# Second layer norm's normalise step moved between engines, and the opening statistics, loads and ones-fills of the attention pipeline reordered

A Trainium2 kernel in raw Bass, reviewed for correctness before it was run.

## The reference

~~~python
import numpy as np
import jax
import jax.numpy as jnp
def _softmax(x, axis=-1):
    return jax.nn.softmax(x, axis=axis)
def _gelu(x):
    return jax.nn.gelu(x, approximate=True)
def _silu(x):
    return jax.nn.silu(x)
def _sigmoid(x):
    return jax.nn.sigmoid(x)
def _layernorm(x, axis=-1, eps=1e-05):
    m = jnp.mean(x, axis=axis, keepdims=True)
    v = jnp.var(x, axis=axis, keepdims=True)
    return (x - m) / jnp.sqrt(v + eps)
def _scatter_add(tgt, idx, src, axis=0):
    return tgt.at[idx].add(src)
def _segment_sum(src, seg, n):
    return jax.ops.segment_sum(src, seg, n)
kernel_name = 'mk_adaln_d1_jaxref_r8_2d99ca'
def setup_inputs(seed: int=0):
    np.random.seed(seed)
    _w = jnp.asarray
    def _L0_attn_setup():
        import jax, jax.numpy as jnp
        import numpy as np
        B, S, D = (2, 256, 128)
        H = 16
        DK = 128
        DV = 128
        EPS = 1e-05
        key = jax.random.key(seed)
        k1, k2, k3, k4 = jax.random.split(key, 4)
        x = jax.random.normal(k1, (B, S, D), dtype=jnp.float32)
        Wq = jax.random.normal(k2, (DK, D), dtype=jnp.float32) * 0.02
        Wk = jax.random.normal(k3, (DK, D), dtype=jnp.float32) * 0.02
        Wv = jax.random.normal(k4, (DV, D), dtype=jnp.float32) * 0.02
        return {'x': x, 'Wq': Wq, 'Wk': Wk, 'Wv': Wv}
    _L0_attn_in = _L0_attn_setup()
    def _L0_ffn_setup():
        import jax, jax.numpy as jnp
        import numpy as np
        B, S, D, H, E, K = (2, 256, 128, 256, 8, 2)
        key = jax.random.key(seed)
        ks = jax.random.split(key, 8)
        s_in = 1.0 / np.sqrt(D)
        s_hid = 1.0 / np.sqrt(H)
        return {'x': jax.random.normal(ks[0], (B, S, D), dtype=jnp.float32), 'w1': jax.random.normal(ks[1], (E, D, H), dtype=jnp.float32) * s_in, 'b1': jax.random.normal(ks[2], (E, H), dtype=jnp.float32) * 0.01, 'w2': jax.random.normal(ks[3], (E, D, H), dtype=jnp.float32) * s_in, 'b2': jax.random.normal(ks[4], (E, H), dtype=jnp.float32) * 0.01, 'w3': jax.random.normal(ks[5], (E, H, D), dtype=jnp.float32) * s_hid, 'b3': jax.random.normal(ks[6], (E, D), dtype=jnp.float32) * 0.01, 'gate_w': jax.random.normal(ks[7], (D, E), dtype=jnp.float32) * s_in}
    _L0_ffn_in = _L0_ffn_setup()
    _L0_c = _w((lambda *s: np.random.randn(*s).astype(np.float32) * 0.05)(16, 128))
    _L0_wmod = _w((lambda *s: np.random.randn(*s).astype(np.float32) * 0.05)(128, 6 * 128) * 128 ** (-0.5))
    _d = {'L0_attn_x': _L0_attn_in['x'], 'L0_attn_Wq': _L0_attn_in['Wq'], 'L0_attn_Wk': _L0_attn_in['Wk'], 'L0_attn_Wv': _L0_attn_in['Wv'], 'L0_ffn_w1': _L0_ffn_in['w1'], 'L0_ffn_b1': _L0_ffn_in['b1'], 'L0_ffn_w2': _L0_ffn_in['w2'], 'L0_ffn_b2': _L0_ffn_in['b2'], 'L0_ffn_w3': _L0_ffn_in['w3'], 'L0_ffn_b3': _L0_ffn_in['b3'], 'L0_ffn_gate_w': _L0_ffn_in['gate_w'], 'L0_c': _L0_c, 'L0_wmod': _L0_wmod}
    _x0 = _d['L0_attn_x']
    _d['L0_attn_x'] = jax.random.normal(jax.random.fold_in(jax.random.key(seed), 1), (16, 512, 128), dtype=_x0.dtype)
    del _x0
    return _d
def reference(L0_attn_x, L0_attn_Wq, L0_attn_Wk, L0_attn_Wv, L0_ffn_w1, L0_ffn_b1, L0_ffn_w2, L0_ffn_b2, L0_ffn_w3, L0_ffn_b3, L0_ffn_gate_w, L0_c, L0_wmod):
    def _L0_attn_ref(x, Wq, Wk, Wv):
        import jax, jax.numpy as jnp
        import numpy as np
        B, S, D = (2, 256, 128)
        H = 16
        DK = 128
        DV = 128
        EPS = 1e-05
        b, s, d = x.shape
        dkh = DK // H
        dvh = DV // H
        Q = (x @ Wq.T).reshape(H, b, s, dkh)
        K = (x @ Wk.T).reshape(H, b, s, dkh)
        V = (x @ Wv.T).reshape(H, b, s, dvh)
        scores = jnp.einsum('hbqd,hbkd->hbqk', Q, K)
        atten = jax.nn.softmax(scores, axis=-1)
        out = jnp.einsum('hbqk,hbkd->hbqd', atten, V).reshape(b, s, -1)
        y = out + x
        mu = jnp.mean(y, axis=(1, 2), keepdims=True)
        var = jnp.var(y, axis=(1, 2), keepdims=True)
        return (y - mu) / jnp.sqrt(var + EPS)
    def _L0_ffn_ref(x, w1, b1, w2, b2, w3, b3, gate_w):
        import jax, jax.numpy as jnp
        import numpy as np
        B, S, D, H, E, K = (2, 256, 128, 256, 8, 2)
        logits = jnp.einsum('bsd,de->bse', x, gate_w)
        top_vals, top_idx = jax.lax.top_k(logits, K)
        gate_scores = jax.nn.softmax(top_vals, axis=-1)
        onehot = jax.nn.one_hot(top_idx, E, dtype=x.dtype)
        w_dense = jnp.einsum('bsk,bske->bse', gate_scores, onehot)
        h = jax.nn.silu(jnp.einsum('bsd,edh->ebsh', x, w1) + b1[:, None, None, :]) * (jnp.einsum('bsd,edh->ebsh', x, w2) + b2[:, None, None, :])
        expert_out = jnp.einsum('ebsh,ehd->ebsd', h, w3) + b3[:, None, None, :]
        return jnp.einsum('ebsd,bse->bsd', expert_out, w_dense)
    x = L0_attn_x
    mod = (_silu(L0_c) @ L0_wmod).reshape(L0_c.shape[0], 6, 1, -1)
    sa, ca, ga, sb, cb, gb = (mod[:, 0], mod[:, 1], mod[:, 2], mod[:, 3], mod[:, 4], mod[:, 5])
    ga = (2 * (ga >= 0) - 1) * jnp.maximum(jnp.abs(ga), 0.25)
    gb = (2 * (gb >= 0) - 1) * jnp.maximum(jnp.abs(gb), 0.25)
    h = _layernorm(x, axis=-1) * (1 + ca) + sa
    x = x + ga * _L0_attn_ref(h, L0_attn_Wq, L0_attn_Wk, L0_attn_Wv)
    h = _layernorm(x, axis=-1) * (1 + cb) + sb
    x = x + gb * _L0_ffn_ref(h, L0_ffn_w1, L0_ffn_b1, L0_ffn_w2, L0_ffn_b2, L0_ffn_w3, L0_ffn_b3, L0_ffn_gate_w)
    return x
_drawn_inputs = setup_inputs
def setup_inputs(seed=0):
    import zlib
    import numpy as np
    out = dict(_drawn_inputs(seed))
    spreads = {}
    factors = {'L0_attn_Wq': 8.0,
     'L0_attn_Wk': 8.0,
     'L0_attn_Wv': 8.0,
     'L0_ffn_b1': 50.381,
     'L0_ffn_b2': 53.035,
     'L0_ffn_b3': 30.673}
    for name, (base, spread) in spreads.items():
        noise = np.random.default_rng([zlib.crc32(name.encode()), seed]).standard_normal(out[name].shape)
        drawn = base * np.exp(spread * noise) if base else spread * noise
        out[name] = jnp.asarray(drawn.astype(out[name].dtype))
    for name, factor in factors.items():
        out[name] = (out[name] * factor).astype(out[name].dtype)
    return out
~~~

## The kernel before

This version passed the check below.

Parts that the change does not touch are left out, as marked.

~~~python
from contextlib import ExitStack
import numpy as np
import concourse.bass as bass
from concourse import mybir
F32 = mybir.dt.float32
BF16 = mybir.dt.bfloat16
F32R = mybir.dt.float32r
U32 = mybir.dt.uint32
I32 = mybir.dt.int32
ALU = mybir.AluOpType
ACT = mybir.ActivationFunctionType
AX_X = mybir.AxisListType.X
P = 128
NB, S, D = 16, 512, 128
HEADS, DK = 16, 8
G = D // DK
TOK = S // HEADS
PARTS = 3
SPREAD = 3
Q_SLOTS = ((0, 0, 0, 2), (1, 0, 1, 2), (2, 0, 0, 1), (2, 1, 0, 1))
K_SLOTS = ((0, 0, 0, 2), (1, 0, 0, 1), (1, 1, 0, 1), (2, 0, 1, 2))
ROWS = 6 * DK
HALF = 64
N8 = HEADS // 2
QUADS = 16
STEPS = 4 * QUADS
LAG = 12
LOADS = 2 * len(Q_SLOTS)
MOVES = 2
PAIR = 2 * TOK
MCOLS = 32
BUFS = 3
TT = S // P
E, HID = 8, 256
HC = HID // P
EPS = 1e-5
BLK = 512
BT = BLK // P
MARKS = (6, 13, NB)
UPTO = [(2 * S * f + E * (BLK - 1)) // BLK for f in MARKS]
FULL = -((E * (BLK - 1) - 2 * S * MARKS[1]) // BLK)
BLOCKS = [FULL, UPTO[2] - FULL]
DONE = [FULL + E, UPTO[1], UPTO[2]]
CAP = NB * S + BLK
SPARE = E * CAP
LEVELS = len(MARKS)
WIDE = D + 2
AT_W, AT_TOKEN = D, D + 1
IDLE_TOKEN = 2 * NB * S
IDLE = 16
IDLE_STEP = 2 * 2 * TT
RING = 7
Y_RING = 4
Y2_RING = 3
FIRST_SUM = 4
LAST_SUMS = MARKS[0]
# ... lines 57 to 60 left out
WCOPY = 4
TWO_ONES = 0x3F803F80
ROOT_GUESS = 0x5F3759DF
ROOT_STEPS = 3
DMA = 16
FRONT = ("x_turn", "q", "k", "v")
# ... lines 67 to 89 left out
MISC = misc_table()
# ... lines 91 to 98 left out
def build(nc, x, wqT, wkT, wvT, w1, b1T, w2, b2T, w3, b3, gate_w, cT, wmod, out):
    ctx = ExitStack()
    with ctx:
        def sb(name, shape, dt=F32):
            return ctx.enter_context(nc.sbuf_tensor(name, shape, dt))
        def sem(name):
            return ctx.enter_context(nc.semaphore(name))
        def dram(name, shape, dt=F32):
            return nc.dram_tensor(name, shape, dt, kind="Internal").ap()
# ... lines 108 to 188 left out
        coded = sb("coded", [P, 2, TT, E])
        best = sb("best", [P, 2, TT])
        pick = sb("pick", [P, 2, TT, E])
        hits = sb("hits", [P, TT, E])
        ahead = sb("ahead", [P, 2, TT, E])
        in_all = sb("in_all", [P, len(MARKS), E])
        placed = sb("placed", [P, 2, TT, E])
        pos = sb("pos", [P, TT, E])
        sums = [sb(f"sums{i}", [P, 2, TT, E // 2 >> i]) for i in range(2)]
        f_mean_neg = sb("f_mean_neg", [P, TT])
        y_mean_neg = sb("y_mean_neg", [P, 1])
        slot_f = sb("slot_f", [P, 2, TT])
        slot = sb("slot", [P, 2, TT], U32)
        root_i = sb("root_i", [P, TT], I32)
        root_t = sb("root_t", [P, TT])
        counts = sb("counts", [1, len(MARKS), E])
        n_i = sb("n_i", [1, 3, E], I32)
        rounded = sb("rounded", [1, 3, E])
        level = sb("level", [1, LEVELS + 1, E])
# ... lines 208 to 223 left out
        with ExitStack() as attention:
            def pair(i):
                Qt.append(attention.enter_context(nc.sbuf_tensor(f"Qt{i}", [P, N8, S], BF16)))
                Kt.append(attention.enter_context(nc.sbuf_tensor(f"Kt{i}", [P, N8, S], BF16)))
            pair(0)
            Vt = attention.enter_context(nc.sbuf_tensor("Vt", [P, 2, HEADS * 4, 2 * DK], F32))
            v_land = attention.enter_context(nc.sbuf_tensor("v_land", [P, HEADS * 4, DK], F32))
            o_sb = attention.enter_context(nc.sbuf_tensor("o_sb", [P, 2, S], F32))
            x_in = attention.enter_context(nc.sbuf_tensor("x_in", [P, TT, D], F32))
            x_norm = attention.enter_context(nc.sbuf_tensor("x_norm", [P, TT, D], F32))
            hT = attention.enter_context(nc.sbuf_tensor("hT", [P, S], F32))
            v_f = attention.enter_context(nc.sbuf_tensor("v_f", [P, TT, D], F32))
            q_f = attention.enter_context(nc.sbuf_tensor("q_f", [P, S], F32))
            k_f = attention.enter_context(nc.sbuf_tensor("k_f", [P, S], F32))
            q_rest = attention.enter_context(nc.sbuf_tensor("q_rest", [P, S], F32))
            k_rest = attention.enter_context(nc.sbuf_tensor("k_rest", [P, S], F32))
            q_parts = attention.enter_context(nc.sbuf_tensor("q_parts", [P, PARTS, S], BF16))
            k_parts = attention.enter_context(nc.sbuf_tensor("k_parts", [P, PARTS, S], BF16))
# ... lines 242 to 259 left out
        bank = [ctx.enter_context(nc.psum_tensor(f"bank{i}", [P, S], F32)) for i in range(8)]
# ... lines 261 to 351 left out
        s_score = sem("s_score")
        s_tied = sem("s_tied")
        s_coded = sem("s_coded")
        s_best = sem("s_best")
        s_pick = sem("s_pick")
        s_hits = sem("s_hits")
        s_ahead = sem("s_ahead")
        s_placed = sem("s_placed")
        s_sums = sem("s_sums")
        s_f_neg = sem("s_f_neg")
        s_y_neg = sem("s_y_neg")
        s_slot_f = sem("s_slot_f")
        s_slot = sem("s_slot")
        s_w_col = sem("s_w_col")
        s_scattered = [sem(f"s_scattered{i}") for i in range(2)]
        s_table = sem("s_table")
        s_idle_row = sem("s_idle_row")
        s_idle_filled = sem("s_idle_filled")
        s_idle = sem("s_idle")
# ... lines 371 to 401 left out
        N_CONST = 15
        TABLE = (25, 54)
        IDLE_KNOWN = 30
        N_BLOCKS = sum(BLOCKS)
# ... lines 406 to 415 left out
        def split(eng, src, rest, parts, done, k):
            eng.tensor_copy(parts[:, 0], src).then_inc(done[0], 1)
            eng.wait_ge(done[0], k + 1)
            eng.tensor_tensor(rest, src, parts[:, 0], ALU.subtract).then_inc(done[1], 1)
            wait_apart(eng, done[1], k + 1)
            eng.tensor_copy(parts[:, 1], rest).then_inc(done[2], 1)
            eng.wait_ge(done[2], k + 1)
            eng.tensor_tensor(parts[:, 2], rest, parts[:, 1], ALU.subtract).then_inc(done[3], 1)
        def set_ones(eng, buf, done):
            for first in (32, HALF + 32):
                eng.memset(Kt[buf][first:first + 32].rearrange("p n q -> p (n q)").bitcast(I32), TWO_ONES)\
                    .then_inc(done, 1)
        @block.sync
        def _(sp):
            sp.dma_start(x_in[:], x[0].rearrange("(t p) c -> p t c", p=P)).then_inc(s_x_in, DMA)
            sp.dma_start(c_sb[:], cT).then_inc(s_c, DMA)
            sp.dma_start(wmod_sb[:].rearrange("p j c -> p (j c)"), wmod).then_inc(s_wmod, DMA)
            for dst, src in (
                (wq_sb[:], wqT), (wk_sb[:], wkT), (wv_sb[:], wvT), (gw_sb[:], gate_w),
            ):
                sp.dma_start(dst, src).then_inc(s_w, DMA)
            for i in range(4):
                low = 1 if i == 0 else 0
                sp.dma_start(x_first[i][:, low:4].rearrange("p b t c -> p (b t) c"),
                             x[4 * i + low:4 * i + 4].rearrange("b (t p) c -> p (b t) c", p=P)).then_inc(s_x_first[i], DMA)
            def x_load(b):
                wait_apart(sp, s_x_norm, TT * b)
                sp.dma_start(x_in[:], x[b].rearrange("(t p) c -> p t c", p=P)).then_inc(s_x_in, DMA)
            def front_store(b, what):
                if what == "x_turn":
                    wait_apart(sp, s_misc_read, misc_index("x_turn", b) + 1)
                    sp.dma_start(h_dram[b], hT[:]).then_inc(s_h_stored, DMA)
                if what == "q":
                    sp.wait_ge(s_split_q[3], b + 1)
                    if b >= 2:
# ... lines 451 to 461 left out
                if what == "v":
                    sp.wait_ge(s_misc_read, misc_index("v", b) + 1)
                    sp.wait_ge(s_v_loaded, b * 4 * DMA)
                    sp.dma_start(v_dram.rearrange("(t p) c -> p t c", p=P), v_f[:]).then_inc(s_v_stored, DMA)
            def q_load(b):
                buf = b % BUFS
                if b >= BUFS:
                    sp.wait_ge(s_b, (b - BUFS + 1) * STEPS)
                elif b:
                    sp.wait_ge(s_x_stats, NB * TT)
                sp.wait_ge(s_q_stored, (b + 1) * PARTS * DMA)
                for group, i, part, count in Q_SLOTS:
                    for a in range(2):
                        row = HALF * a + group + SPREAD * DK * i
                        rows = slice(row, row + SPREAD * DK * count - group, SPREAD)
                        sp.dma_start(Qt[buf][rows].rearrange("r n q -> r (n q)"),
                                     q_dram[b % 2, part:part + count, :, N8 * a:N8 * a + N8]
                                     .rearrange("i d n g s -> (i d) (n g s)")).then_inc(s_q_landed[b % 2], DMA)
            def k_load(b):
# ... lines 481 to 483 left out
                else:
                    sp.wait_ge(s_clear_odd, 2 * b)
                sp.wait_ge(s_k_stored, (b + 1) * PARTS * DMA)
                for group, i, part, count in K_SLOTS:
# ... lines 488 to 531 left out
            def x2_store(b):
                wait_apart(sp, s_misc_read, misc_index("z_turn", b) + 1)
                sp.dma_start(x2_dram[b].rearrange("(t p) c -> p t c", p=P), x2_out[:]).then_inc(s_x2_stored, DMA)
            def mod_load(f):
                if f >= 2:
# ... lines 537 to 655 left out
                sp.wait_ge(s_split_q[(0, 2, 3)[i]], 1)
                sp.dma_start(q_dram[0, i].rearrange("d n g s -> g d n s"),
                             q_parts[:, i].rearrange("c (n s) -> c n s", s=TOK)).then_inc(s_q_stored, DMA)
            for i in range(PARTS):
                sp.wait_ge(s_split_k[(0, 2, 3)[i]], 1)
                sp.dma_start(k_dram[0, i].rearrange("d n g s -> g d n s"),
                             k_parts[:, i].rearrange("c (n s) -> c n s", s=TOK)).then_inc(s_k_stored, DMA)
            front_store(0, "x_turn")
            q_load(0)
            front_store(0, "v")
            v_load(0)
            x_load(2)
            front_store(1, "x_turn")
            front_store(1, "q")
            front_store(1, "k")
            front_store(1, "v")
            sp.wait_ge(s_mod_rows, 1)
            sp.dma_start(mod_dram, mod_rows[:].rearrange("b j c -> b (j c)")).then_inc(s_mod_stored, DMA)
            over_stages(sp, stage)
# ... lines 675 to 713 left out
        def _(pool):
# ... lines 715 to 737 left out
            def expert_bias():
                pool.wait_ge(s_bias_in, 3 * DMA)
                pool.wait_ge(s_expert_w, (2 + HC) * DMA)
                pool.tensor_copy(w3b_all[:, :, AT_B1:W3B], bias_sb[:].rearrange("p k e -> p e k")).then_inc(s_w3b, 1)
            def split_q(b):
                wait_apart(pool, s_misc_read, misc_index("q", b) + 1)
                if later(b):
                    wait_apart(pool, s_q_stored, b * PARTS * DMA)
                split(pool, q_f[:], q_rest[:], q_parts, s_split_q, b)
            def split_k(b):
                wait_apart(pool, s_misc_read, misc_index("k", b) + 1)
                if later(b):
# ... lines 750 to 757 left out
            def relay_v(b, par):
# ... lines 759 to 761 left out
                pool.tensor_copy(Vt[:, par, :, 0:DK], v_land[:]).then_inc(s_v_relaid, 1)
            def x_power(first, last):
                at = slice(TT * first, TT * last)
                pool.wait_ge(s_x_ve, x_group(first) + 1)
                pool.tensor_tensor(x_rstd[:, at], x_ve[:, at], neg_half[:, at], ALU.pow).then_inc(s_x_rstd, 1)
            def x_halves(first):
                at = slice(TT * first, NB * TT)
                even, odd = (x_stats[:, first:NB, :, 3 * k:3 * k + 3].rearrange("p b t c -> p (b t) c") for k in range(2))
                pool.wait_ge(s_x_stats, NB * TT)
                pool.tensor_tensor(x_mv[:, at, 0], even[:, :, 1], odd[:, :, 1], ALU.add).then_inc(s_x_halves, 1)
                pool.tensor_tensor(x_apart[:], even[:, :, 1], odd[:, :, 1], ALU.subtract).then_inc(s_x_halves, 1)
                pool.tensor_tensor(x_inner[:], even[:, :, 2], odd[:, :, 2], ALU.add).then_inc(s_x_halves, 1)
                pool.wait_ge(s_x_halves, 3)
                pool.tensor_scalar(x_mv[:, at, 0], x_mv[:, at, 0], 0.5, None, ALU.mult).then_inc(s_x_mv, (NB - first) * TT)
                pool.tensor_tensor(x_apart[:], x_apart[:], x_apart[:], ALU.mult).then_inc(s_x_halves, 1)
                pool.tensor_scalar(x_inner[:], x_inner[:], 1.0 / D, EPS, ALU.mult, ALU.add).then_inc(s_x_halves, 1)
                pool.wait_ge(s_x_halves, 5)
                pool.tensor_scalar(x_apart[:], x_apart[:], 0.25, None, ALU.mult).then_inc(s_x_halves, 1)
                pool.wait_ge(s_x_halves, 6)
                pool.tensor_tensor(x_ve[:, at], x_inner[:], x_apart[:], ALU.add).then_inc(s_x_ve, 1)
            def f_sums(f):
                pool.wait_ge(s_f_mv, TT * (f + 1))
                pool.tensor_scalar(f_ve[:], f_mv[:, :, 1], EPS, None, ALU.add).then_inc(s_f_ve, 1)
            def f_move(f):
                pool.tensor_scalar(f_mean_neg[:], f_mv[:, :, 0], -1.0, None, ALU.mult).then_inc(s_f_neg, 1)
                pool.wait_ge(s_f_neg, f + 1)
                pool.wait_ge(s_f_rstd, f + 1)
                if f:
                    pool.wait_ge(s_f_norm, TT * f)
                pool.tensor_tensor(f_shift[:], f_mean_neg[:], f_rstd[:], ALU.mult).then_inc(s_f_shift, 1)
            def y_move(b):
                pool.wait_ge(s_y_rstd, b + 1)
                if b:
                    pool.wait_ge(s_z, b)
                pool.tensor_tensor(y_scale[:], mod[:, 2, b:b + 1], y_rstd[:], ALU.mult).then_inc(s_y_scale, 1)
                pool.tensor_scalar(y_mean_neg[:], y_mean[:], -1.0, None, ALU.mult).then_inc(s_y_neg, 1)
                pool.wait_ge(s_y_scale, b + 1)
                pool.wait_ge(s_y_neg, b + 1)
                pool.tensor_tensor(y_shift[:], y_mean_neg[:], y_scale[:], ALU.mult).then_inc(s_y_shift, 1)
            def gap(f):
                pool.wait_ge(s_top, TT * (f + 1))
                if f:
                    pool.wait_ge(s_gap_exp, f)
                pool.tensor_tensor(top_gap[:], top[:, :, 0], top[:, :, 1], ALU.subtract).then_inc(s_gap, 1)
            def gap_one(f):
                pool.wait_ge(s_gap_exp, f + 1)
                if f:
                    pool.wait_ge(s_score, 3 * f)
                pool.tensor_scalar(gap_sum[:], gap_exp[:], 1.0, None, ALU.add).then_inc(s_score, 1)
            def second_score(f):
                pool.wait_ge(s_score, 3 * f + 2)
# ... lines 813 to 839 left out
            def y_normal(b):
# ... lines 841 to 845 left out
                if b:
                    pool.wait_ge(s_misc_full, misc_index("z_turn", b - 1) + 1)
                pool.tensor_scalar(z[:], y[:], y_mean[:], y_scale[:], ALU.subtract, ALU.mult).then_inc(s_z, 1)
            def add_h(b):
                pool.wait_ge(s_back, (b + 1) * 6 * DMA)
# ... lines 851 to 860 left out
            def front_power(f):
                pool.wait_ge(s_f_ve, f + 1)
                pool.tensor_tensor(f_rstd[:], f_ve[:], neg_half[:, 0:TT], ALU.pow).then_inc(s_f_rstd, 1)
            def front_rows(f):
                par = f % 2
                pool.wait_ge(s_f_norm, TT * (f + 1))
                pool.wait_ge(s_mod_all[par], (f // 2 + 1) * DMA)
                pool.tensor_tensor(f_scaled[:], f_norm[:], mod_all[:, par, 1].unsqueeze(1).broadcast_to([P, TT, D]),
                                   ALU.mult).then_inc(s_f_scaled, 1)
                pool.wait_ge(s_f_scaled, f + 1)
                if f >= 2:
                    pool.wait_ge(s_scattered[par], 2 * TT * (f // 2) * DMA)
# ... lines 873 to 917 left out
                pool.wait_ge(s_h_row, 2 * (f + 1))
                pool.wait_ge(s_token, 2 * (f + 1))
            def scatter(f, k):
                for t in range(TT):
                    pool.indirect_dma_start(rows_dram, bass.IndirectOffsetOnAxis(ap=slot[:, k, t:t + 1], axis=0),
                                            rows[:, f % 2, k, t], None).then_inc(s_scattered[f % 2], DMA)
            def stage(b, par):
                if has(b, 1, NB):
                    split_max(b - 1, 1)
                if has(b, 0, NB - 1):
                    relay_v(b, par)
                if has(b, 3, NB):
                    f_sums(b - 3)
                    front_power(b - 3)
                    f_move(b - 3)
                if has(b, 4, NB):
                    scatter(b - 4, 1)
                if has(b, 3, NB):
                    front_rows(b - 3)
                if has(b, 2, NB + 1):
                    add_h(b - 2)
                if has(b, 1, NB - 3):
                    split_q(b + 2)
                    split_k(b + 2)
                if b == 2:
                    idle_rows(3)
                if has(b, 0, NB - 1):
                    split_max(b, 0)
                if b == 0:
                    x_rows(3)
                if b == 1:
                    idle_rows(2)
                if b == 2:
                    expert_bias()
                if b == 0:
                    split_q(2)
                    split_k(2)
                    idle_rows(1)
                if has(b, 3, NB):
                    gap(b - 3)
# ... lines 958 to 967 left out
                if has(b, 3, NB):
# ... lines 969 to 971 left out
                    scatter(b - 3, 0)
            x_power(0, 1)
            pool.wait_ge(s_x_rstd, 1)
            set_ones(pool, 0, s_clear)
            pool.wait_ge(s_clear, 3)
            x_power(1, 2)
            x_power(2, 3)
            pool.memset(rows[:], 0.0).then_inc(s_idle_row, 1)
            idle_rows(0)
            pool.wait_ge(s_idle_row, 2)
            pool.wait_ge(s_x_stats, NB * TT)
            set_ones(pool, 1, s_clear_odd)
            set_ones(pool, 2, s_clear_odd)
            pool.wait_ge(s_clear_odd, 4)
            x_halves(3)
            x_power(3, NB)
            split_q(1)
            split_k(1)
            over_stages(pool, stage)
            def scatter_y(n):
                pool.wait_ge(s_y_row, n + 1)
                for t in range(BT):
                    pool.indirect_dma_start(y2_dram,
                                            bass.IndirectOffsetOnAxis(
                                                ap=row_in[n % RING][:, t, AT_TOKEN:AT_TOKEN + 1].bitcast(U32), axis=0),
                                            y_rows[n % Y_RING][:, t], None).then_inc(s_y_scattered[n % Y_RING], DMA)
            def piece(n):
                steps = {
# ... lines 1000 to 1009 left out
        def _(dve):
# ... lines 1011 to 1045 left out
            def aggregate(st, mv, k, s_st, s_mv):
                wait_apart(dve, s_st, TT * (k + 1))
                for t in range(TT):
                    dve.bn_aggr(mv[:, t], st[:, t]).then_inc(s_mv, 1)
            def front_stats(b):
                if b == 0:
                    dve.wait_ge(s_x_in, DMA)
# ... lines 1053 to 1055 left out
                for t in range(TT):
                    dve.bn_stats(x_stats[:, b, t], src[:, t]).then_inc(s_x_stats, 1)
            def front_sum(b):
                dve.wait_ge(s_x_stats, TT * (b + 1))
                for t in range(TT):
                    dve.bn_aggr(x_mv[:, TT * b + t], x_stats[:, b, t]).then_inc(s_x_mv, 1)
            def front_variance(first, last):
                at = slice(TT * first, TT * last)
                dve.wait_ge(s_x_mv, TT * last)
                dve.tensor_scalar(x_ve[:, at], x_mv[:, at, 1], EPS, None, ALU.add).then_inc(s_x_ve, 1)
            def front_shift(first, last):
                at = slice(TT * first, TT * last)
# ... lines 1068 to 1107 left out
            def end_mean(b):
# ... lines 1109 to 1112 left out
                dve.wait_ge(s_misc_read, misc_index("mean", b) + 1)
                dve.tensor_tensor(y_dev[:], y_mv[:, 0:1], y_mean[:], ALU.subtract).then_inc(s_y_dev, 1)
            def end_square(b):
                dve.wait_ge(s_y_dev, b + 1)
                dve.scalar_tensor_tensor(y_sq[:], y_dev[:], y_dev[:], y_mv[:, 1:2], ALU.mult, ALU.add).then_inc(s_y_sq, 1)
            def end_var(b):
                dve.wait_ge(s_misc_full, misc_index("var", b) + 1)
                dve.tensor_scalar(y_ve[:], misc[:, 0:1], EPS, None, ALU.add).then_inc(s_misc_read, 1)
                if b == NB - 1:
                    dve.wait_ge(s_misc_read, misc_index("var", b) + 1)
# ... lines 1123 to 1131 left out
            def end_x2(b):
                dve.wait_ge(s_misc_full, misc_index("z_turn", b) + 1)
                if later(b):
                    dve.wait_ge(s_x2_stored, b * DMA)
                    dve.wait_ge(s_f_norm, TT * b)
                dve.wait_ge(s_x_back, (b + 1) * DMA)
                dve.tensor_tensor(x2_out[:].rearrange("p t c -> p (t c)"), misc[:],
                                  x_back[:].rearrange("p t c -> p (t c)"), ALU.add).then_inc(s_misc_read, 1)
            def front_x2(f, tiles):
                dve.wait_ge(s_misc_read, misc_index("z_turn", f) + 1)
                for t in tiles:
                    dve.bn_stats(f_stats[:, t], x2_out[:, t]).then_inc(s_f_stats, 1)
            def front_sums(f):
                if f:
                    dve.wait_ge(s_f_norm, TT * f)
                aggregate(f_stats, f_mv, f, s_f_stats, s_f_mv)
                if f >= NB - 2:
                    dve.wait_ge(s_f_mv, TT * (f + 1))
                    dve.tensor_scalar(f_ve[:], f_mv[:, :, 1], EPS, None, ALU.add).then_inc(s_f_ve, 1)
                    dve.wait_ge(s_f_ve, f + 1)
                    root(f_rstd[:], f_ve[:], TT, s_f_rstd)
            def front_rows(f):
                par = f % 2
                dve.wait_ge(s_f_norm, TT * (f + 1))
                dve.wait_ge(s_mod_all[par], (f // 2 + 1) * DMA)
                dve.tensor_tensor(f_scaled[:], f_norm[:], mod_all[:, par, 1].unsqueeze(1).broadcast_to([P, TT, D]),
                                  ALU.mult).then_inc(s_f_scaled, 1)
                dve.wait_ge(s_f_scaled, f + 1)
                dve.wait_ge(s_scattered[par], 2 * TT * (f // 2) * DMA)
                dve.tensor_tensor(rows[:, par, 0, :, 0:D], f_scaled[:],
                                  mod_all[:, par, 0].unsqueeze(1).broadcast_to([P, TT, D]), ALU.add).then_inc(s_h_row, 1)
            def front_shift2(f):
                dve.wait_ge(s_f_rstd, f + 1)
                dve.scalar_tensor_tensor(f_shift[:], f_mv[:, :, 0], -1.0, f_rstd[:], ALU.mult, ALU.mult).then_inc(s_f_shift, 1)
            def front_top(f):
                dve.wait_ge(s_misc_full, misc_index("logits", f) + 1)
# ... lines 1168 to 1173 left out
            def front_tied(f):
                dve.wait_ge(s_top, TT * (f + 1))
                if f >= NB - 2:
                    dve.wait_ge(s_gap_exp, f)
                    dve.tensor_tensor(top_gap[:], top[:, :, 0], top[:, :, 1], ALU.subtract).then_inc(s_gap, 1)
                dve.tensor_tensor(tied[:], logits[:].unsqueeze(1).broadcast_to([P, 2, TT, E]),
                                  top[:, :, 0:2].rearrange("p t k -> p k t").unsqueeze(3).broadcast_to([P, 2, TT, E]),
# ... lines 1181 to 1216 left out
            def front_score(f):
                dve.wait_ge(s_gap_exp, f + 1)
                dve.tensor_scalar(gap_sum[:], gap_exp[:], 1.0, None, ALU.add).then_inc(s_score, 1)
                dve.wait_ge(s_score, 3 * f + 1)
                if f:
# ... lines 1222 to 1233 left out
            def count(m):
                dve.wait_ge(s_misc_full, misc_index("count", m) + 1)
                if m == 2:
                    put(dve.tensor_copy(idle_at[:], misc[0:1, 0:E]))
                    assert table_step[0] == IDLE_KNOWN
                dve.tensor_tensor(counts[:, m], misc[0:1, 0:E], region[0:1], ALU.subtract).then_inc(s_misc_read, 1)
            table_step = [0]
            def put(ins):
# ... lines 1242 to 1280 left out
            def table_blocks(g, v):
# ... lines 1282 to 1286 left out
                for i in range(1, v):
                    put(dve.scalar_tensor_tensor(block_e_f[:, 0:nb], past[:, :, E * i - 1], -float(E), block_e_f[:, 0:nb],
                                                 ALU.mult, ALU.add))
                put(dve.tensor_scalar(block_e_f[:, 0:nb], block_e_f[:, 0:nb], float(E - 1), None, ALU.min))
                put(dve.tensor_copy(block_e[g][:], block_e_f[:, 0:nb]))
                put(dve.tensor_tensor(past, past, jump[:, 0:j].unsqueeze(1).broadcast_to([1, nb, j]), ALU.mult))
# ... lines 1293 to 1295 left out
                put(dve.tensor_tensor(block_at_f[:, 0:nb], block_at_f[:, 0:nb], starts[:, 0:1].broadcast_to([1, nb]), ALU.add))
                put(dve.tensor_copy(block_at[g][:], block_at_f[:, 0:nb]))
                assert table_step[0] == TABLE[g], table_step[0]
            def side(b, r, h):
                if has(b, 3, NB):
                    if r == 0 and h in (0, 2):
                        front_x2(b - 3, (h, h + 1))
                    if (r, h) == (1, 0):
                        front_sums(b - 3)
                    if (r, h) == (7, 3):
                        front_top(b - 3)
                    if (r, h) == (9, 1):
                        front_tied(b - 3)
                    if (r, h) == (9, 3):
                        front_best(b - 3, 0)
                    if (r, h) == (10, 1):
                        front_pick(b - 3, 0)
                    if (r, h) == (10, 3):
                        front_best(b - 3, 1)
# ... lines 1315 to 1321 left out
                        end_inv(b - 2)
                    if (r, h) == (7, 0):
                        end_stats(b - 2)
                    if (r, h) == (8, 3):
                        end_mean(b - 2)
                    if (r, h) == (9, 2):
                        end_square(b - 2)
                    if (r, h) == (11, 3):
                        end_var(b - 2)
                if b == 0 and (r, h) == (8, 0):
                    front_shift(3, NB)
                if b == NB and (r, h) == (3, 0):
                    count(0)
                if b == NB and (r, h) == (4, 0):
                    count(1)
                    table_levels()
                    table_upto(2)
                    table_blocks(0, 2)
                if b == NB and (r, h) == (6, 2):
                    table_taken()
                if b == NB and r in (1, 2) and h == 1:
                    expert_rest(r - 1)
                if b == NB and (r, h) == (11, 0):
                    for n in range(2):
                        weights(n)
# ... lines 1347 to 1377 left out
            def expert_rest(k):
                dve.wait_ge(s_w_first, WCOPY)
                at = slice(HID * k, HID * (k + 1))
                dve.tensor_tensor(w12_parts[:, :, 1, at], w12_parts[:, :, 1, at].bitcast(F32),
                                  w12_parts[:, :, 0, at].bitcast(F32), ALU.subtract).then_inc(s_w_rest, 1)
            dve.memset(pv_bank[:], 0.0).then_inc(s_clear, 1)
            front_stats(0)
# ... lines 1385 to 1390 left out
            dve.wait_ge(s_misc_read, misc_index("k", 0) + 1)
            split(dve, k_f[:], k_rest[:], k_parts, s_split_k, 0)
            for b in (1, 2):
                front_stats(b)
                front_sum(b)
                front_variance(b, b + 1)
            front_stats(3)
            front_shift(1, 2)
            front_shift(2, 3)
            for b in range(4, NB):
                front_stats(b)
            over_stages(dve, stage)
            def piece(n):
                steps = {
                    0: lambda: (end_inv(NB - 1), end_x2(NB - 2), front_x2(NB - 2, range(TT)), front_sums(NB - 2),
                                front_shift2(NB - 2)),
                    2: lambda: (end_stats(NB - 1), front_rows(NB - 2)), 3: lambda: (end_mean(NB - 1), end_square(NB - 1)),
                    4: lambda: (end_var(NB - 1), end_shift(NB - 1)),
                    6: lambda: (end_x2(NB - 1), front_x2(NB - 1, range(TT)), front_sums(NB - 1), front_shift2(NB - 1)),
# ... lines 1410 to 1464 left out
        def _(act):
            act.wait_ge(s_c, DMA)
            act.activation(c_silu[:], c_sb[:], ACT.Silu).then_inc(s_c_silu, 1)
            def evacuate(what, b, g=0):
# ... lines 1469 to 1494 left out
                ins.then_inc(s_misc_read, 1)
            def front_norm(b, tiles):
                if tiles[0] == 0:
                    act.wait_ge(s_x_in, (b + 1) * DMA)
# ... lines 1499 to 1534 left out
                act.wait_ge(s_gap, f + 1)
                if f:
                    act.wait_ge(s_score, 3 * f)
                act.activation(gap_exp[:], top_gap[:], ACT.Exp, scale=-1.0).then_inc(s_gap_exp, 1)
            def expert_first(i):
                act.wait_ge(s_expert_w, (2 + HC) * DMA)
                at = slice(E // WCOPY * i, E // WCOPY * (i + 1))
                act.activation(w12_parts[:, at, 0], w12_parts[:, at, 1].bitcast(F32), ACT.Copy).then_inc(s_w_first, 1)
            def front_norm2(f, tiles):
                act.wait_ge(s_f_shift, f + 1)
                if f:
                    act.wait_ge(s_f_scaled, f)
                for t in tiles:
                    act.activation(f_norm[:, t], x2_out[:, t], ACT.Identity, bias=f_shift[:, t:t + 1],
                                   scale=f_rstd[:, t:t + 1]).then_inc(s_f_norm, 1)
            def stage(b, par):
                def before(r):
                    for q, what, ub, g in misc_uses(b):
                        if q == r - 1 and what == "max_rows":
                            max_move(ub, g)
                    if r == 3 and has(b, 3, NB):
                        front_norm2(b - 3, (0, 1))
                    if r == 13 and has(b, 1, WCOPY):
                        expert_first(b - 1)
                    if r == 4 and b == 0:
                        front_norm(2, range(TT))
                    if r == 14 and has(b, 2, NB - 1):
                        end_z(b - 2)
                    if r == 10 and has(b, 3, NB):
                        front_gap(b - 3)
                def halfway(r):
                    for q, what, ub, g in misc_uses(b):
                        if q == r and what in ("x_turn", "q", "k", "v", "max_rows", "h_turn"):
                            evacuate(what, ub, g)
                    if r == 3 and has(b, 3, NB):
                        front_norm2(b - 3, (2, 3))
                    done = r - 1 + QUADS - LAG
                    if 1 <= r <= LAG + 1 and done % 4 == 0 and has(b, 1, NB):
                        o_store(b - 1, done // 4 - 1)
                for r in range(QUADS):
                    before(r)
                    if r < LAG and has(b, 1, NB):
                        exps(b - 1, r + QUADS - LAG, lambda: halfway(r))
                    elif r >= LAG and has(b, 0, NB - 1):
                        exps(b, r - LAG, lambda: halfway(r))
                    else:
                        halfway(r)
                    if r <= LAG and (r + QUADS - LAG) % 4 == 0 and has(b, 1, NB):
                        copy_o(b - 1, (r + QUADS - LAG) // 4 - 1)
            def k_load():
                act.wait_ge(s_clear, 3)
                act.wait_ge(s_k_stored, PARTS * DMA)
                for group, i, part, count in K_SLOTS:
                    for a in range(2):
                        row = HALF * a + group + SPREAD * DK * i
                        rows = slice(row, row + SPREAD * DK * count - group, SPREAD)
                        act.dma_start(Kt[0][rows].rearrange("r n q -> r (n q)"),
                                      k_dram[0, part:part + count, :, N8 * a:N8 * a + N8]
                                      .rearrange("i d n g s -> (i d) (n g s)")).then_inc(s_k_landed[0], DMA)
            front_norm(0, range(TT))
            act.wait_ge(s_mod, 1)
            for what in FRONT:
                evacuate(what, 0)
            k_load()
            front_norm(1, range(TT))
            over_stages(act, stage)
            def piece(n):
                steps = {
                    1: lambda: front_norm2(NB - 2, range(TT)), 2: lambda: row_copy(NB - 2),
                    5: lambda: (end_z(NB - 1), evacuate("h_turn", NB - 2)), 7: lambda: front_norm2(NB - 1, range(TT)),
                    8: lambda: front_gap(NB - 2), 9: lambda: (row_copy(NB - 1), evacuate("h_turn", NB - 1)),
                    11: lambda: front_gap(NB - 1),
                }
                if n in steps:
# ... lines 1609 to 1858 left out
def kernel(**inputs):
# ... lines 1860 to 1871 left out
    args = {n[3:]: nc.dram_tensor(n, v.shape, F32, kind="ExternalInput").ap() for n, v in laid.items()}
    args["out"] = nc.dram_tensor("out", (NB, S, D), F32, kind="ExternalOutput").ap()
# ... lines 1874 to 1876 left out
~~~

## The change

The change takes the second layer norm's normalise step off ScalarE. In the staged loop VectorE now subtracts the mean and multiplies by the reciprocal root, one tile per sub-step. This makes GpSimd's shift computation unnecessary, and ScalarE keeps the step only for the last two batches. At the start, the fourth bulk load of `x` and the last four batches of statistics move later, and the waits that guard the second and third Q/K buffers are narrowed to what each buffer reuses. Stage 0 can then begin before all the statistics are done.

~~~diff
--- before.py
+++ after.py
@@ -194,9 +194,8 @@
         in_all = sb("in_all", [P, len(MARKS), E])
         placed = sb("placed", [P, 2, TT, E])
         pos = sb("pos", [P, TT, E])
         sums = [sb(f"sums{i}", [P, 2, TT, E // 2 >> i]) for i in range(2)]
-        f_mean_neg = sb("f_mean_neg", [P, TT])
         y_mean_neg = sb("y_mean_neg", [P, 1])
         slot_f = sb("slot_f", [P, 2, TT])
         slot = sb("slot", [P, 2, TT], U32)
         root_i = sb("root_i", [P, TT], I32)
@@ -357,9 +356,8 @@
         s_hits = sem("s_hits")
         s_ahead = sem("s_ahead")
         s_placed = sem("s_placed")
         s_sums = sem("s_sums")
-        s_f_neg = sem("s_f_neg")
         s_y_neg = sem("s_y_neg")
         s_slot_f = sem("s_slot_f")
         s_slot = sem("s_slot")
         s_w_col = sem("s_w_col")
@@ -433,12 +431,14 @@
             for dst, src in (
                 (wq_sb[:], wqT), (wk_sb[:], wkT), (wv_sb[:], wvT), (gw_sb[:], gate_w),
             ):
                 sp.dma_start(dst, src).then_inc(s_w, DMA)
-            for i in range(4):
+            def first_load(i):
                 low = 1 if i == 0 else 0
                 sp.dma_start(x_first[i][:, low:4].rearrange("p b t c -> p (b t) c"),
                              x[4 * i + low:4 * i + 4].rearrange("b (t p) c -> p (b t) c", p=P)).then_inc(s_x_first[i], DMA)
+            for i in range(3):
+                first_load(i)
             def x_load(b):
                 wait_apart(sp, s_x_norm, TT * b)
                 sp.dma_start(x_in[:], x[b].rearrange("(t p) c -> p t c", p=P)).then_inc(s_x_in, DMA)
             def front_store(b, what):
@@ -467,9 +467,9 @@
                 buf = b % BUFS
                 if b >= BUFS:
                     sp.wait_ge(s_b, (b - BUFS + 1) * STEPS)
                 elif b:
-                    sp.wait_ge(s_x_stats, NB * TT)
+                    sp.wait_ge(s_x_stats, (8 * b - 4) * TT)
                 sp.wait_ge(s_q_stored, (b + 1) * PARTS * DMA)
                 for group, i, part, count in Q_SLOTS:
                     for a in range(2):
                         row = HALF * a + group + SPREAD * DK * i
@@ -661,8 +661,9 @@
                 sp.dma_start(k_dram[0, i].rearrange("d n g s -> g d n s"),
                              k_parts[:, i].rearrange("c (n s) -> c n s", s=TOK)).then_inc(s_k_stored, DMA)
             front_store(0, "x_turn")
             q_load(0)
+            first_load(3)
             front_store(0, "v")
             v_load(0)
             x_load(2)
             front_store(1, "x_turn")
@@ -781,15 +782,8 @@
                 pool.tensor_tensor(x_ve[:, at], x_inner[:], x_apart[:], ALU.add).then_inc(s_x_ve, 1)
             def f_sums(f):
                 pool.wait_ge(s_f_mv, TT * (f + 1))
                 pool.tensor_scalar(f_ve[:], f_mv[:, :, 1], EPS, None, ALU.add).then_inc(s_f_ve, 1)
-            def f_move(f):
-                pool.tensor_scalar(f_mean_neg[:], f_mv[:, :, 0], -1.0, None, ALU.mult).then_inc(s_f_neg, 1)
-                pool.wait_ge(s_f_neg, f + 1)
-                pool.wait_ge(s_f_rstd, f + 1)
-                if f:
-                    pool.wait_ge(s_f_norm, TT * f)
-                pool.tensor_tensor(f_shift[:], f_mean_neg[:], f_rstd[:], ALU.mult).then_inc(s_f_shift, 1)
             def y_move(b):
                 pool.wait_ge(s_y_rstd, b + 1)
                 if b:
                     pool.wait_ge(s_z, b)
@@ -923,14 +917,16 @@
                                             rows[:, f % 2, k, t], None).then_inc(s_scattered[f % 2], DMA)
             def stage(b, par):
                 if has(b, 1, NB):
                     split_max(b - 1, 1)
+                if b == 0:
+                    split_q(1)
+                    split_k(1)
                 if has(b, 0, NB - 1):
                     relay_v(b, par)
                 if has(b, 3, NB):
                     f_sums(b - 3)
                     front_power(b - 3)
-                    f_move(b - 3)
                 if has(b, 4, NB):
                     scatter(b - 4, 1)
                 if has(b, 3, NB):
                     front_rows(b - 3)
@@ -940,12 +936,17 @@
                     split_q(b + 2)
                     split_k(b + 2)
                 if b == 2:
                     idle_rows(3)
+                if b == 0:
+                    x_halves(3)
+                    x_power(3, NB)
                 if has(b, 0, NB - 1):
                     split_max(b, 0)
                 if b == 0:
                     x_rows(3)
+                    set_ones(pool, 2, s_clear_odd)
+                    pool.wait_ge(s_clear_odd, 4)
                 if b == 1:
                     idle_rows(2)
                 if b == 2:
                     expert_bias()
@@ -978,16 +979,11 @@
             x_power(2, 3)
             pool.memset(rows[:], 0.0).then_inc(s_idle_row, 1)
             idle_rows(0)
             pool.wait_ge(s_idle_row, 2)
-            pool.wait_ge(s_x_stats, NB * TT)
+            pool.wait_ge(s_x_stats, 8 * TT)
             set_ones(pool, 1, s_clear_odd)
-            set_ones(pool, 2, s_clear_odd)
-            pool.wait_ge(s_clear_odd, 4)
-            x_halves(3)
-            x_power(3, NB)
-            split_q(1)
-            split_k(1)
+            pool.wait_ge(s_clear_odd, 2)
             over_stages(pool, stage)
             def scatter_y(n):
                 pool.wait_ge(s_y_row, n + 1)
                 for t in range(BT):
@@ -1140,8 +1136,14 @@
             def front_x2(f, tiles):
                 dve.wait_ge(s_misc_read, misc_index("z_turn", f) + 1)
                 for t in tiles:
                     dve.bn_stats(f_stats[:, t], x2_out[:, t]).then_inc(s_f_stats, 1)
+            def front_norm2(f, t):
+                dve.wait_ge(s_f_rstd, f + 1)
+                if f:
+                    dve.wait_ge(s_f_scaled, f)
+                dve.tensor_scalar(f_norm[:, t], x2_out[:, t], f_mv[:, t, 0:1], f_rstd[:, t:t + 1], ALU.subtract, ALU.mult)\
+                    .then_inc(s_f_norm, 1)
             def front_sums(f):
                 if f:
                     dve.wait_ge(s_f_norm, TT * f)
                 aggregate(f_stats, f_mv, f, s_f_stats, s_f_mv)
@@ -1301,8 +1303,10 @@
                     if r == 0 and h in (0, 2):
                         front_x2(b - 3, (h, h + 1))
                     if (r, h) == (1, 0):
                         front_sums(b - 3)
+                    if r == 3:
+                        front_norm2(b - 3, h)
                     if (r, h) == (7, 3):
                         front_top(b - 3)
                     if (r, h) == (9, 1):
                         front_tied(b - 3)
@@ -1327,9 +1331,11 @@
                     if (r, h) == (9, 2):
                         end_square(b - 2)
                     if (r, h) == (11, 3):
                         end_var(b - 2)
-                if b == 0 and (r, h) == (8, 0):
+                if b == 0 and r in (2, 3, 4, 5) and h == 0:
+                    front_stats(NB - 6 + r)
+                if b == 0 and (r, h) == (9, 0):
                     front_shift(3, NB)
                 if b == NB and (r, h) == (3, 0):
                     count(0)
                 if b == NB and (r, h) == (4, 0):
@@ -1396,9 +1402,9 @@
                 front_variance(b, b + 1)
             front_stats(3)
             front_shift(1, 2)
             front_shift(2, 3)
-            for b in range(4, NB):
+            for b in range(4, NB - 4):
                 front_stats(b)
             over_stages(dve, stage)
             def piece(n):
                 steps = {
@@ -1540,21 +1546,18 @@
                 act.wait_ge(s_expert_w, (2 + HC) * DMA)
                 at = slice(E // WCOPY * i, E // WCOPY * (i + 1))
                 act.activation(w12_parts[:, at, 0], w12_parts[:, at, 1].bitcast(F32), ACT.Copy).then_inc(s_w_first, 1)
             def front_norm2(f, tiles):
-                act.wait_ge(s_f_shift, f + 1)
-                if f:
-                    act.wait_ge(s_f_scaled, f)
+                act.wait_ge(s_f_shift, f - NB + 3)
+                act.wait_ge(s_f_scaled, f)
                 for t in tiles:
                     act.activation(f_norm[:, t], x2_out[:, t], ACT.Identity, bias=f_shift[:, t:t + 1],
                                    scale=f_rstd[:, t:t + 1]).then_inc(s_f_norm, 1)
             def stage(b, par):
                 def before(r):
                     for q, what, ub, g in misc_uses(b):
                         if q == r - 1 and what == "max_rows":
                             max_move(ub, g)
-                    if r == 3 and has(b, 3, NB):
-                        front_norm2(b - 3, (0, 1))
                     if r == 13 and has(b, 1, WCOPY):
                         expert_first(b - 1)
                     if r == 4 and b == 0:
                         front_norm(2, range(TT))
@@ -1565,10 +1568,8 @@
                 def halfway(r):
                     for q, what, ub, g in misc_uses(b):
                         if q == r and what in ("x_turn", "q", "k", "v", "max_rows", "h_turn"):
                             evacuate(what, ub, g)
-                    if r == 3 and has(b, 3, NB):
-                        front_norm2(b - 3, (2, 3))
                     done = r - 1 + QUADS - LAG
                     if 1 <= r <= LAG + 1 and done % 4 == 0 and has(b, 1, NB):
                         o_store(b - 1, done // 4 - 1)
                 for r in range(QUADS):
@@ -1594,10 +1595,10 @@
             front_norm(0, range(TT))
             act.wait_ge(s_mod, 1)
             for what in FRONT:
                 evacuate(what, 0)
+            front_norm(1, range(TT))
             k_load()
-            front_norm(1, range(TT))
             over_stages(act, stage)
             def piece(n):
                 steps = {
                     1: lambda: front_norm2(NB - 2, range(TT)), 2: lambda: row_copy(NB - 2),
~~~

## The check

The check is the build for the chip, then a run in the instruction-level simulator with its race detector on. The run must end, and the outputs must be finite and agree with the reference within bounds. The ways it can end:

A. it passes
B. a data race: two accesses to the same memory (SBUF, PSUM or DRAM) that nothing orders, a PSUM bank conflict among them
C. a semaphore race: a wait that different increments can meet, or an increment or clear that is not ordered with a wait and can change what the wait sees
D. deadlock or hang: instructions wait on each other for ever, whether the build finds the cycle, the simulator stops, or the run times out
E. NaN or inf turns up in an output or on the way
F. wrong values: finite, but they differ from the reference by more than the check allows
G. a read of memory that was never written or still holds another tile's data, or an access out of bounds
H. the build refuses the kernel: no space, an operand or instruction that the hardware rules do not allow, or a check of the builder such as low-precision accumulation
I. the chip stops the program with an error

## The review, before the run

**Buffers 1 and 2 against `x_first` (least trust).** The old `s_x_stats >= NB * TT` waits imply that `Qt`/`Kt` 1 and 2 reuse the memory of `x_first`. The allocation lines are not shown. An `x_first` tile is 4·4·128·4 = 8 KiB per partition, and a `Qt` or `Kt` is 8·512·2 = 8 KiB. With `pair` allocating Q then K, the mapping is `Qt1`=`x_first[0]`, `Kt1`=[1], `Qt2`=[2], `Kt2`=[3].
- `q_load`: `(8 * b - 4) * TT` gives 4·TT for b=1 (batches 0–3) and 12·TT for b=2 (batches 8–11). Both match.
- `set_ones(pool, 1, ...)` follows `8 * TT`, so batches 4–7 are read.
- `set_ones(pool, 2, ...)` follows `x_halves(3)`, which waits for `NB * TT`.
- `k_load(1)` and `k_load(2)` wait for `s_clear_odd` at 2 and 4. Each fill adds 2, and Pool waits for 2 before the second fill.

**Stage 0 for a cycle.**
- `front_stats(NB - 6 + r)` for r=2..5 covers batches 12..15 once each; the earlier loop stops at 11.
- Batch 12 needs `first_load(3)`, which SP issues after `q_load(0)`. That needs only batch 0's splits and stores, which precede the stages.
- Pool runs `split_q(1)`, `split_k(1)`, `relay_v(0)`, then `x_halves(3)`, which needs VectorE at r=5.
- Maxima for rounds 0–5 need batch 0's Q and K, not `split_max(0, 0)` or anything after it in Pool.
- `front_shift(3, NB)` at (9, 0) needs `x_power(3, NB)`. Everything before that in Pool needs VectorE no later than r=5, plus early ScalarE evacuations of batch 1.

**ScalarE prologue.** `front_norm(1)` now precedes `k_load()`. It needs `x_load(1)` and `front_shift(1, 2)`, and neither depends on ScalarE's K load. `k_load` still waits for `s_clear` 3 and the K stores.

**VectorE `front_norm2`.**
- The four h values at r==3 give TT=4 increments of `s_f_norm` per batch, as before.
- `f_mv` is written by VectorE itself. `s_f_rstd >= f + 1` comes from Pool after it waited for `s_f_mv`, so the same-engine read is ordered.
- `f_norm` reuse waits for `s_f_scaled >= f`.
- `f_mv` and `f_rstd` reuse: `front_sums(f)` waits for `s_f_norm >= TT * f`, and Pool's next `f_rstd` write follows the new `s_f_mv`.
- `end_x2` also waits for `s_f_norm`, now VectorE's own count. It needs the previous batch's normalise, issued at r=3 of an earlier or the same stage. `front_x2` at r=0 needs `end_x2` of its own batch already done, which fits.
- A new stall exists at (3, 0) on Pool's `front_power(b - 3)`. Ahead of it are stage b-1's work, `split_max(b - 1, 1)`, `relay_v(b)` and `f_sums(b - 3)`. These appear to need only VectorE work issued ahead of (3, 0), though some slot code is hidden.

**Lost indirect ordering.** Pool used to learn of ScalarE's progress through `s_f_norm`. For `y`, the chain still runs `end_z` → PE `z_turn` → VectorE `end_x2` → `front_norm2` → Pool. `top_gap`, `y_scale` and `gap_exp` have explicit waits.

**Last two batches.**
- `s_f_shift` now counts only `front_shift2`: `f - NB + 3` is 1 for f=14 and 2 for f=15.
- ScalarE's increments of `s_f_norm` start at 56, after `s_f_scaled >= 14`. Pool reached that count only after seeing all 56 VectorE increments, so the two engines' increments cannot mix.
- `f_shift` is rewritten for 15 only after `s_f_norm >= 60`.

**Operands and numerics.** Both pointer scalars, `f_mv[:, t, 0:1]` and `f_rstd[:, t:t + 1]`, are `[P, 1]` fp32, so they share one dtype, as the Trainium skill's page "VectorE: DVE Perf Modes" requires of two `[P, 1]` scalars in one instruction. Subtract then multiply in fp32 equals the former scale-and-shift up to rounding. The removed `f_mean_neg` and `s_f_neg` have no visible users left.

Chances: A 82%, B 6%, C 2%, D 5%, E 1%, F 2%, G 1%, H 1%, I 0%.
Forecast: A

## The result

The version failed with a data race.

~~~text
RaceCondition: Serialization hazard (Pool instruction with Q7 core 2 writing SBUF partitions 32-47 then Pool instruction with Q7 core 0 writing SBUF partitions 32-47): the earlier instruction is Pool instruction #54 and engine Pool is only synchronized with Pool instructions through #53 when the current instruction issues; two Q7 cores both reading, or both writing, the same 16 SBUF partitions at the same time can corrupt data and hang the Pool engine (seen on trn2 hardware). Make the Pool engine wait for the earlier instruction's completion before it issues the current one.
Earlier instruction:
I-2026 :  PL TensorTensor out=[dt.float32@x_norm_set:[[512, 128], [1, 512]]] in=[dt.float32@x_norm_set:[[512, 128], [1, 512]], dt.float32@x_shift_set+12:[[64, 128], [1, 4], [0, 128]]] op=AluOpType.add  update:S[s_x_norm]+=4
Current instruction:
I-2027 :  PL Memset out=[dt.int32@Kt2_set+65536:[[2048, 32], [1, 2048]]] mode=Const constant=1065369472  update:S[s_clear_odd]++1
~~~

## The repair

A later version passed the same check. Against the failing version:

~~~diff
--- before.py
+++ after.py
@@ -938,18 +938,19 @@
                 if b == 2:
                     idle_rows(3)
                 if b == 0:
                     x_halves(3)
                     x_power(3, NB)
                 if has(b, 0, NB - 1):
                     split_max(b, 0)
                 if b == 0:
                     x_rows(3)
+                    pool.wait_ge(s_x_norm, 4 * TT)
                     set_ones(pool, 2, s_clear_odd)
                     pool.wait_ge(s_clear_odd, 4)
                 if b == 1:
                     idle_rows(2)
                 if b == 2:
                     expert_bias()
                 if b == 0:
                     split_q(2)
                     split_k(2)
~~~

## Why

The fault is in GpSimd's `stage` for `b == 0`, where the change put the last two of these lines behind the first:

`x_rows(3)`
`set_ones(pool, 2, s_clear_odd)`
`pool.wait_ge(s_clear_odd, 4)`

Nothing stands between the first two. The tool names exactly this pair. The earlier instruction is a `TensorTensor` add on `x_norm_set` over 128 partitions, reading `x_shift_set+12`. The offset 12 is `TT * 3`, so it is the add for batch 3 in `x_rows(3)`, and it adds 4 to `s_x_norm`. The current instruction is the first memset of `set_ones`, with `first` equal to 32. Its output is `Kt2_set+65536` with rows of 2048 elements, and 65536 / 2048 = 32, so it covers partitions 32 to 63.

The two write different tensors, and no byte is shared. The conflict is over which core serves the partitions. In the add, which starts at partition 0, core 2 writes partitions 32-47. In the memset, which starts at partition 32, the tool gives partitions 32-47 to core 0. The core number thus appears to count from the instruction's start partition; this is inferred from the message.

The Trainium skill's page "GPSIMD Engine Reference" says a core begins the next Pool instruction as soon as its own share of the last one is done. Core 0 can therefore finish its share of the add and start the memset on partitions 32-47 while core 2 is still writing there. The tool says Pool is synchronized only through #53, and the add is #54.

The version before kept a wait on both sides of each group of such fills. For buffer 0 these were `pool.wait_ge(s_x_rstd, 1)` and `pool.wait_ge(s_clear, 3)`. For buffers 1 and 2 the leading waits were `pool.wait_ge(s_idle_row, 2)` and `pool.wait_ge(s_x_stats, NB * TT)`, and the trailing one was `pool.wait_ge(s_clear_odd, 4)`. The two odd fills stood back to back, so core 0 followed core 0 on partitions 32-47. The change split them. Buffer 1 kept waits on both sides. Buffer 2 took along only the trailing one and landed behind a full-width Pool write.

The repair is a single line, `pool.wait_ge(s_x_norm, 4 * TT)`, placed between `x_rows(3)` and the fill. The value is 16. ScalarE's printed `front_norm` calls cover batches 0, 1 and 2. At `TT` increments each, the count `x_load` also relies on with `TT * b`, they give 12. The add's own `+=4` makes 16. Counting only those, 16 cannot be reached without the add having completed.

This cures the fault, because Pool now waits for the completion of the very instruction named, which is what the message asks for. It does not hide the pair from the checker. The value also counts ScalarE's `front_norm(2)` at r=4 of stage 0, and the passing run shows no cycle in that.

Nothing else differs between the failing version and the repaired one. The VectorE `front_norm2`, the later statistics, the narrower `s_x_stats` waits and the swapped `k_load()` all stay and pass the check. They have no part in the failure.

The body of `x_rows` is left out and that of `front_norm` is cut, so the increments per ScalarE tile rest on the counts above.

## On a chip

Yes, by the tool's message: two Q7 cores writing the same 16 partitions at the same time can corrupt data and hang the Pool engine, and it says this was seen on trn2 hardware. The skill's GPSIMD page supports the overlap itself, since consecutive Pool instructions are no barrier between cores, but it does not describe this write-against-write case. No chip run is shown, so how often this kernel would be hit is not known.

## The review in hindsight

The step nearest the fault is "`set_ones(pool, 2, ...)` follows `x_halves(3)`, which waits for `NB * TT`." It is true, and it closes the question of whether the fill overwrites `x_first` too early. No step of the review sets the fill against Pool's own preceding instruction, the end of `x_rows(3)`.

The signs were printed. `set_ones` writes `Kt[buf][first:first + 32]` with `first` at 32 and 96, so its start partition is not 0. In the version before, every group of fills stood between a wait and another wait, including `pool.wait_ge(s_x_rstd, 1)` ahead of buffer 0. In the diff the buffer 2 fill has a wait after it and none before it. The body of `x_rows` is left out, so its last instruction could not be read, but the missing leading wait could.

The section on lost ordering looked only at what Pool used to learn from ScalarE through `s_f_norm`. It did not list Pool-to-Pool pairs made newly adjacent by the move. The review's other closed points agree with the repaired version passing.

## What to carry to other kernels

When a GpSimd instruction that covers only some partitions is moved, look at the Pool instructions now before it whose completion Pool has not yet waited for, and at those after it up to a wait that covers it, even if they touch other tensors. If start partitions differ, work out which core serves each group of 16 in both, counting cores from the instruction's start partition as the message appears to do. If different cores both write or both read the same group, or one reads what another wrote, Pool must first wait for the earlier instruction's completion. If an instruction had a wait on each side in the old place, find which neighbour each wait covered, and check that the new neighbours are covered too; the old wait carried along may not cover them.
